# Reordering the TensorE step of the attention pipeline: the first-norm transposes and the score matmuls

A Trainium2 kernel in raw Bass, reviewed for correctness before it was run.

## The reference

~~~python
import numpy as np
import jax
import jax.numpy as jnp
def _softmax(x, axis=-1):
    return jax.nn.softmax(x, axis=axis)
def _gelu(x):
    return jax.nn.gelu(x, approximate=True)
def _silu(x):
    return jax.nn.silu(x)
def _sigmoid(x):
    return jax.nn.sigmoid(x)
def _layernorm(x, axis=-1, eps=1e-05):
    m = jnp.mean(x, axis=axis, keepdims=True)
    v = jnp.var(x, axis=axis, keepdims=True)
    return (x - m) / jnp.sqrt(v + eps)
def _scatter_add(tgt, idx, src, axis=0):
    return tgt.at[idx].add(src)
def _segment_sum(src, seg, n):
    return jax.ops.segment_sum(src, seg, n)
kernel_name = 'mk_rec_standalone_d1_rec_r8_3a41ec'
def setup_inputs(seed: int=0):
    np.random.seed(seed)
    _w = jnp.asarray
    def _rec_inputs():
        import jax
        import jax.numpy as jnp
        _rk = jax.random.key(seed)
        r_x = -0.000392918 + 0.999932 * jax.random.normal(jax.random.fold_in(_rk, 1), (512, 32, 128), jnp.float32)
        r_noise = 0.000227908 + 0.99994 * jax.random.normal(jax.random.fold_in(_rk, 2), (512, 32, 8), jnp.float32)
        return (r_x, r_noise)
    r_x, r_noise = _rec_inputs()
    def _L0_rec_setup():
        import jax, jax.numpy as jnp
        import numpy as np
        NEG_INF = -1e+30
        def _layer_norm(x, w, b, eps=1e-05):
            mu = jnp.mean(x, axis=-1, keepdims=True)
            var = jnp.mean(jnp.square(x - mu), axis=-1, keepdims=True)
            return (x - mu) * jax.lax.rsqrt(var + eps) * w + b
        key = jax.random.key(seed)
        ks = jax.random.split(key, 24)
        B, T, C = (512, 32, 128)
        H, hs = (4, 32)
        E, K = (8, 2)
        Hf = 4 * C
        s = 0.02
        inp = {'x': jax.random.normal(ks[0], (B, T, C), jnp.float32), 'noise': jax.random.normal(ks[1], (B, T, E), jnp.float32), 'ln1_w': jnp.ones((C,), jnp.float32), 'ln1_b': jnp.zeros((C,), jnp.float32), 'ln2_w': jnp.ones((C,), jnp.float32), 'ln2_b': jnp.zeros((C,), jnp.float32), 'Wq': s * jax.random.normal(ks[2], (H, C, hs), jnp.float32), 'Wk': s * jax.random.normal(ks[3], (H, C, hs), jnp.float32), 'Wv': s * jax.random.normal(ks[4], (H, C, hs), jnp.float32), 'Wo': s * jax.random.normal(ks[5], (C, C), jnp.float32), 'bo': jnp.zeros((C,), jnp.float32), 'Wr': s * jax.random.normal(ks[6], (C, E), jnp.float32), 'br': jnp.zeros((E,), jnp.float32), 'Wn': s * jax.random.normal(ks[7], (C, E), jnp.float32), 'bn': jnp.zeros((E,), jnp.float32), 'Wsk': s * jax.random.normal(ks[8], (C, 1), jnp.float32), 'bsk': jnp.zeros((1,), jnp.float32), 'W1': s * jax.random.normal(ks[9], (E, C, Hf), jnp.float32), 'b1': jnp.zeros((E, Hf), jnp.float32), 'W2': s * jax.random.normal(ks[10], (E, Hf, C), jnp.float32), 'b2': jnp.zeros((E, C), jnp.float32), 'top_k': K}
        return inp
    _L0_rec_all = _L0_rec_setup()
    _L0_rec_in = {k: v for k, v in _L0_rec_all.items() if k in ('ln1_w', 'ln1_b', 'ln2_w', 'ln2_b', 'Wq', 'Wk', 'Wv', 'Wo', 'bo', 'Wr', 'br', 'Wn', 'bn', 'Wsk', 'bsk', 'W1', 'b1', 'W2', 'b2')}
    del _L0_rec_all
    return {'r_x': r_x, 'r_noise': r_noise, 'L0_rec_ln1_w': _L0_rec_in['ln1_w'], 'L0_rec_ln1_b': _L0_rec_in['ln1_b'], 'L0_rec_ln2_w': _L0_rec_in['ln2_w'], 'L0_rec_ln2_b': _L0_rec_in['ln2_b'], 'L0_rec_Wq': _L0_rec_in['Wq'], 'L0_rec_Wk': _L0_rec_in['Wk'], 'L0_rec_Wv': _L0_rec_in['Wv'], 'L0_rec_Wo': _L0_rec_in['Wo'], 'L0_rec_bo': _L0_rec_in['bo'], 'L0_rec_Wr': _L0_rec_in['Wr'], 'L0_rec_br': _L0_rec_in['br'], 'L0_rec_Wn': _L0_rec_in['Wn'], 'L0_rec_bn': _L0_rec_in['bn'], 'L0_rec_Wsk': _L0_rec_in['Wsk'], 'L0_rec_bsk': _L0_rec_in['bsk'], 'L0_rec_W1': _L0_rec_in['W1'], 'L0_rec_b1': _L0_rec_in['b1'], 'L0_rec_W2': _L0_rec_in['W2'], 'L0_rec_b2': _L0_rec_in['b2']}
def reference(r_x, r_noise, L0_rec_ln1_w, L0_rec_ln1_b, L0_rec_ln2_w, L0_rec_ln2_b, L0_rec_Wq, L0_rec_Wk, L0_rec_Wv, L0_rec_Wo, L0_rec_bo, L0_rec_Wr, L0_rec_br, L0_rec_Wn, L0_rec_bn, L0_rec_Wsk, L0_rec_bsk, L0_rec_W1, L0_rec_b1, L0_rec_W2, L0_rec_b2):
    import jax
    import jax.numpy as jnp
    def _L0_rec_ref(x, noise, ln1_w, ln1_b, ln2_w, ln2_b, Wq, Wk, Wv, Wo, bo, Wr, br, Wn, bn, Wsk, bsk, W1, b1, W2, b2, top_k):
        import jax, jax.numpy as jnp
        import numpy as np
        NEG_INF = -1e+30
        def _layer_norm(x, w, b, eps=1e-05):
            mu = jnp.mean(x, axis=-1, keepdims=True)
            var = jnp.mean(jnp.square(x - mu), axis=-1, keepdims=True)
            return (x - mu) * jax.lax.rsqrt(var + eps) * w + b
        B, T, C = x.shape
        E = Wr.shape[-1]
        h = _layer_norm(x, ln1_w, ln1_b)
        q = jnp.einsum('btc,hcs->bhts', h, Wq)
        k = jnp.einsum('btc,hcs->bhts', h, Wk)
        v = jnp.einsum('btc,hcs->bhts', h, Wv)
        scale = float(C) ** (-0.5)
        wei = jnp.einsum('bhts,bhus->bhtu', q, k) * scale
        causal = jnp.tril(jnp.ones((T, T), bool))
        wei = jnp.where(causal, wei, NEG_INF)
        wei = jax.nn.softmax(wei, axis=-1)
        attn = jnp.einsum('bhtu,bhus->bhts', wei, v)
        attn = attn.transpose(0, 2, 1, 3).reshape(B, T, C)
        x = x + attn @ Wo + bo
        nx = _layer_norm(x, ln2_w, ln2_b)
        logits = nx @ Wr + br
        noise_logits = nx @ Wn + bn
        noisy = logits + noise * jax.nn.softplus(noise_logits)
        _, idx = jax.lax.top_k(noisy, top_k)
        topmask = jax.nn.one_hot(idx, E, dtype=bool).any(axis=-2)
        router_out = jax.nn.softmax(jnp.where(topmask, noisy, NEG_INF), axis=-1)
        skip_prob = jax.nn.sigmoid(nx @ Wsk + bsk)[..., 0]
        non_skip = skip_prob <= 0.5
        expert_out = jnp.zeros_like(nx)
        for e in range(E):
            fe = jax.nn.relu(nx @ W1[e] + b1[e]) @ W2[e] + b2[e]
            expert_out = expert_out + router_out[..., e:e + 1] * fe
        final = jnp.where(non_skip[..., None], x + expert_out, x)
        return final
    y = _L0_rec_ref(r_x, r_noise, L0_rec_ln1_w, L0_rec_ln1_b, L0_rec_ln2_w, L0_rec_ln2_b, L0_rec_Wq, L0_rec_Wk, L0_rec_Wv, L0_rec_Wo, L0_rec_bo, L0_rec_Wr, L0_rec_br, L0_rec_Wn, L0_rec_bn, L0_rec_Wsk, L0_rec_bsk, L0_rec_W1, L0_rec_b1, L0_rec_W2, L0_rec_b2, 2)
    return y
_drawn_inputs = setup_inputs
def setup_inputs(seed=0):
    import zlib
    import numpy as np
    out = dict(_drawn_inputs(seed))
    spreads = {'L0_rec_ln1_w': (1.0, 0.6),
     'L0_rec_ln1_b': (0.0, 0.8),
     'L0_rec_ln2_w': (1.0, 0.594),
     'L0_rec_ln2_b': (0.0, 0.517),
     'L0_rec_bo': (0.0, 0.1),
     'L0_rec_br': (0.0, 0.41),
     'L0_rec_bn': (0.0, 0.588),
     'L0_rec_b1': (0.0, 0.538),
     'L0_rec_b2': (0.0, 0.1)}
    factors = {'L0_rec_Wq': 8.0,
     'L0_rec_Wk': 8.0,
     'L0_rec_Wv': 2.706,
     'L0_rec_Wo': 2.752,
     'L0_rec_Wn': 3.513}
    for name, (base, spread) in spreads.items():
        noise = np.random.default_rng([zlib.crc32(name.encode()), seed]).standard_normal(out[name].shape)
        drawn = base * np.exp(spread * noise) if base else spread * noise
        out[name] = jnp.asarray(drawn.astype(out[name].dtype))
    for name, factor in factors.items():
        out[name] = (out[name] * factor).astype(out[name].dtype)
    return out
~~~

## The kernel before

This version passed the check below.

Parts that the change does not touch are left out, as marked.

~~~python
from contextlib import ExitStack
import concourse.bass as bass
from concourse import mybir
ALU = mybir.AluOpType
ACT = mybir.ActivationFunctionType
AX = mybir.AxisListType
F32 = mybir.dt.float32
F32R = mybir.dt.float32r
BF16 = mybir.dt.bfloat16
U32 = mybir.dt.uint32
P = 128
EPS = 1e-5
NEG = -1e30
def wait(eng, sem, value):
    if not (isinstance(value, int) and value <= 0):
        eng.wait_ge(sem, value)
def build(nc, x, noise, ln1_w, ln1_b, ln2_w, ln2_b, Wq, Wk, Wv, Wo, bo, Wr, br, Wn, bn, Wsk, bsk,
          W1, b1, W2, b2, out):
    B, T, C = x.shape
    H, _, HS = Wq.shape
    E, _, HF = W1.shape
    K = 2
    N = B * T
    J = 4
    G = J * P
    NG = N // G
    NB = P // T
    CH = HF // P
    MG = K * N // G + E
    ER = N + G
    RW = 132
    LW = 96
    NL = 2 * E + 1
    FAR = 1 << 24
    BLANKS = 5
    SCALE = float(C) ** -0.5
# ... lines 37 to 40 left out
    rows = nc.dram_tensor("expert_rows", [E * ER + BLANKS * G, RW], F32, kind="Internal").ap()
    results = nc.dram_tensor("expert_results", [K * N, C], F32, kind="Internal").ap()
    results_t = results.rearrange("(k n p) c -> p k n c", k=K, p=P)
    wsplit1 = nc.dram_tensor("split_weights1", [E * P, 2 * HF + CH], F32, kind="Internal").ap()
    wsplit2 = nc.dram_tensor("split_weights2", [E * P, 2 * HF + 1], F32, kind="Internal").ap()
    ctx = ExitStack()
    with ctx:
        def sb(name, shape, dt=F32):
            return ctx.enter_context(nc.sbuf_tensor(name, shape, dt))
        def sem(name):
            return ctx.enter_context(nc.semaphore(name))
# ... lines 52 to 91 left out
        shift = sb("shift", [P, 2, J])
        z1 = sb("z1", [P, 2, J, C])
        z2 = sb("z2", [P, 2, J, C])
        hT = sb("hT", [C, G])
# ... lines 96 to 159 left out
        yin = [y.rearrange("p k (j c) -> p k j c", c=C).bitcast(F32) for y in yin]
        half = z1
        fin = z2
        xg = [pay[:, i // 2, i % 2] for i in range(4)]
        yrow = [(z1, z2)[i // 2][:, i % 2] for i in range(4)]
        ps = ctx.enter_context(nc.psum_tensor("ps", [P, 8, 512], F32))
        s_x_in0 = sem("x_in0")
# ... lines 167 to 190 left out
        s_norm_r0 = sem("norm_r0")
        s_z1 = sem("z1_made")
        s_z2 = sem("z2_made")
        s_z1T_made = sem("z1T_made")
        s_hT_made = sem("hT_made")
        s_q_made = sem("q_made")
# ... lines 197 to 211 left out
        s_wo_made = sem("wo_made")
        s_x1_made = sem("x1_made")
        s_z2T_made = sem("z2T_made")
        s_nT_made = sem("nT_made")
# ... lines 216 to 226 left out
        s_table = sem("table")
        s_fill_u = sem("fill_u")
        s_gate_exp = sem("gate_exp")
        s_gate = sem("gate")
        s_pads_out = sem("pads_out")
        s_zeros_set = sem("zeros_set")
        s_results_zeroed = sem("results_zeroed")
        s_e_in0 = sem("e_in0")
        s_e_in1 = sem("e_in1")
        s_e_in2 = sem("e_in2")
        s_e_in3 = sem("e_in3")
        s_w1_in0 = sem("w1_in0")
        s_w1_in1 = sem("w1_in1")
        s_w1_in2 = sem("w1_in2")
        s_w1_in3 = sem("w1_in3")
        s_w2_in0 = sem("w2_in0")
        s_w2_in1 = sem("w2_in1")
        s_w2_in2 = sem("w2_in2")
        s_w2_in3 = sem("w2_in3")
        s_words_kept = sem("words_kept")
        s_xgT_made = sem("xgT_made")
        s_x32_made = sem("x32_made")
        s_x_hi = sem("x_hi")
        s_x_lo = sem("x_lo")
        s_h_made = sem("h_made")
        s_h32_made = sem("h32_made")
        s_h_hi = sem("h_hi")
        s_h_lo = sem("h_lo")
        s_y_part = sem("y_part")
        s_yT_made = sem("yT_made")
        s_yrow_made = sem("yrow_made")
        s_yrow_copied = sem("yrow_copied")
        s_res_out0 = sem("res_out0")
        s_res_out1 = sem("res_out1")
        s_res_out2 = sem("res_out2")
        s_res_out3 = sem("res_out3")
        s_f_in0 = sem("f_in0")
        s_f_in1 = sem("f_in1")
        s_f_in2 = sem("f_in2")
        s_f_in3 = sem("f_in3")
        s_f_half = sem("f_half")
        s_f_made = sem("f_made")
        s_f_out0 = sem("f_out0")
        s_f_out1 = sem("f_out1")
        x_in, sent = [s_x_in0, s_x_in1], [s_sent0, s_sent1]
        w1_in, w2_in = [s_w1_in0, s_w1_in1, s_w1_in2, s_w1_in3], [s_w2_in0, s_w2_in1, s_w2_in2, s_w2_in3]
        e_in = [s_e_in0, s_e_in1, s_e_in2, s_e_in3]
        res_out = [s_res_out0, s_res_out1, s_res_out2, s_res_out3]
        f_in, f_out = [s_f_in0, s_f_in1, s_f_in2, s_f_in3], [s_f_out0, s_f_out1]
        Y_BANKS = (4, 7)
        NORM = 7
        ROUTE = 14
        E1 = E + 1
        BIAS = 6
        SENT = 16 * K * J
        CONSTS = 16 * 11
        TABLE = 16
        pay_u = pay[:].bitcast(U32)
        blank_u = blank[:].bitcast(U32)
        def pair(n, par, per):
            if isinstance(n, int):
                return (n // 2) * per
            return n * (per // 2) - par * (per // 2)
        def quad(n, slot, per):
            if isinstance(n, int):
                return (n // 4) * per
            return n * (per // 4) - slot * (per // 4)
        def blocks(eng, body):
            eng.wait_ge(s_table, TABLE)
            used = eng.value_load(blocks_more[0:1, 0:1], min_val=0, max_val=MG - 4) + 4
            for i in range(4):
                body(i, i)
            with eng.Fori(4, MG - 3, 4) as i:
                with eng.If(i < used):
                    for d in range(4):
                        body(i + d, d)
            return used
        def tiles(a, n):
            return a[:, bass.ds(n * J, J), :]
        def tile(a, n, j):
            return a[:, bass.ds(n * J + j, 1), :]
        def pipeline(eng, step):
            for t in range(-2, 5):
                step(t, t % 2)
            with eng.Fori(5, NG - 4, 2) as t:
                step(t, 1)
                step(t + 1, 0)
            for t in range(NG - 3, NG + 3):
                step(t, t % 2)
        def apart(eng, *waits):
            known = [(q, v if isinstance(v, int) else eng.to_reg(v)) for q, v in waits]
            if not all(isinstance(v, int) for _, v in known):
                eng.wait_ge(s_pool_consts, 1)
            for q, v in known:
                wait(eng, q, v)
        def live(n):
            return not isinstance(n, int) or 0 <= n < NG
        def splits(t):
            at = {**{e - 2: e for e in range(4)}, **{NG - 7 + e: e for e in range(4, E)}}
            return at.get(t) if isinstance(t, int) else None
        def has(i):
            return not isinstance(i, int) or i >= 0
        def upto(n):
            return min(n, NG) if isinstance(n, int) else n
        block = ctx.enter_context(nc.Block())
        @block.sync
        def _(sp):
            def load_x(n, par):
                apart(sp, (s_z1, n - 1))
                sp.dma_start(tiles(xres, n), xt[:, bass.ds(n * J, J), :]).then_inc(x_in[par], 16)
            def zero_results(n):
                sp.dma_start(results[bass.ds(n * K * G, K * G), :].rearrange("(p r) c -> p r c", p=P),
                             zeros[:].unsqueeze(1).to_broadcast([P, K * J, C])).then_inc(s_results_zeroed, 16)
            load_x(0, 0)
            load_x(1, 1)
            sp.dma_start(norm1[:, 0:1], ln1_w.unsqueeze(1)).then_inc(s_consts_in, 16)
            sp.dma_start(norm1[:, 1:2], ln1_b.unsqueeze(1)).then_inc(s_consts_in, 16)
            sp.dma_start(norm2[:, 0:1], ln2_w.unsqueeze(1)).then_inc(s_consts_in, 16)
            sp.dma_start(norm2[:, 1:2], ln2_b.unsqueeze(1)).then_inc(s_consts_in, 16)
            sp.dma_start(wq[:], Wq.rearrange("h c s -> c h s")).then_inc(s_consts_in, 16)
            sp.dma_start(wk[:], Wk.rearrange("h c s -> c h s")).then_inc(s_consts_in, 16)
            sp.dma_start(wv[:], Wv.rearrange("h c s -> c h s")).then_inc(s_consts_in, 16)
            sp.dma_start(wo[:], Wo).then_inc(s_consts_in, 16)
            sp.wait_ge(s_router_zeroed, 1)
            sp.dma_start(wrouter[:, 0:E], Wr).then_inc(s_consts_in, 16)
            sp.dma_start(wrouter[:, E:2 * E], Wn).then_inc(s_consts_in, 16)
            sp.dma_start(wrouter[:, 2 * E:NL], Wsk).then_inc(s_consts_in, 16)
            sp.wait_ge(s_bias_zero, 2)
            sp.dma_start(bias_f[:, LW:LW + C], bo.partition_broadcast(P)).then_inc(s_biases_in, 16)
            sp.dma_start(bias_f[:, 0:E], br.partition_broadcast(P)).then_inc(s_biases_in, 16)
            sp.dma_start(bias_f[:, E:2 * E], bn.partition_broadcast(P)).then_inc(s_biases_in, 16)
            sp.dma_start(bias_f[:, 2 * E:NL], bsk.partition_broadcast(P)).then_inc(s_biases_in, 16)
            sp.dma_start(noise_sb[:], noise_t).then_inc(s_noise_in, 16)
            sp.wait_ge(s_zeros_set, 1)
            with sp.Fori(2, NG - 1, 2) as n:
                load_x(n, 0)
                zero_results(n)
                load_x(n + 1, 1)
                zero_results(n + 1)
            zero_results(0)
            zero_results(1)
            with nc.allow_non_contiguous_dma(reason="a few KB of biases"):
                for e in range(E):
                    sp.dma_start(bias_t[:, e, 0:CH], b1[e].rearrange("(k p) -> p k", p=P)).then_inc(s_biases_in, 16)
                    sp.dma_start(bias_t[:, e, CH:CH + 1], b2[e].unsqueeze(1)).then_inc(s_biases_in, 16)
            sp.wait_ge(s_biases_in, 16 * (4 + 2 * E))
            with nc.allow_non_contiguous_dma(reason="a few KB of biases"):
                sp.dma_start(wsplit1.rearrange("(e p) w -> p e w", p=P)[:, :, 2 * HF:],
                             bias_t[:, :, 0:CH]).then_inc(s_bias_out, 16)
                sp.dma_start(wsplit2.rearrange("(e p) w -> p e w", p=P)[:, :, 2 * HF:],
                             bias_t[:, :, CH:CH + 1]).then_inc(s_bias_out, 16)
            sp.wait_ge(s_blank_word, 1)
            for e in range(BLANKS):
                sp.dma_start(rows[E * ER + e * G:E * ER + (e + 1) * G, :].rearrange("(p j) c -> p j c", j=J),
                             blank[:]).then_inc(s_blank_out, 16)
            sp.wait_ge(s_fill_u, 1)
            for e in range(E):
                first = sp.value_load(fill_u[0:1, e:e + 1], min_val=0, max_val=E * ER - G)
                sp.dma_start(rows[bass.ds(first, G), :].rearrange("(p j) c -> p j c", j=J),
                             blank[:]).then_inc(s_pads_out, 16)
            sp.wait_ge(s_blank_out, 16 * BLANKS)
            sp.wait_ge(s_pads_out, 16 * E)
            sp.wait_ge(s_bias_out, 32)
            sp.wait_ge(s_table, TABLE)
            sp.wait_ge(s_cut_out, 32 * E)
            for q in sent:
                sp.wait_ge(q, SENT * NG // 2)
            def load_block(i, slot):
                row = sp.value_load(rows_at[0:1, bass.ds(i, 1)], min_val=0, max_val=E * ER + (BLANKS - 1) * G)
                at = sp.value_load(weights_at[0:1, bass.ds(i, 1)], min_val=0, max_val=(E - 1) * P)
                apart(sp, (s_x32_made, i - 3),
                          (s_words_kept, i - 3))
                sp.dma_start(xg[slot], rows[bass.ds(row, G), :].rearrange("(p j) c -> p j c", j=J)
                             ).then_inc(e_in[slot], 16)
                apart(sp, (s_yT_made, i - 3))
                sp.dma_start(w1x[:, slot].bitcast(F32), wsplit1[bass.ds(at, P), :]).then_inc(w1_in[slot], 16)
                sp.dma_start(w2x[:, slot].bitcast(F32), wsplit2[bass.ds(at, P), :]).then_inc(w2_in[slot], 16)
            load_block(0, 0)
            used = blocks(sp, lambda i, slot: load_block(i + 1, (slot + 1) % 4))
            apart(sp, *[(q, used * (16 * J // 4)) for q in res_out])
            def load_results(n, slot):
                apart(sp, (s_f_made, n - 3))
                for k in range(K):
                    sp.dma_start(yin[slot][:, k], results_t[:, k, bass.ds(n * J, J), :]).then_inc(f_in[slot], 16)
            for n in range(4):
                load_results(n, n)
            with sp.Fori(4, NG - 3, 4) as n:
                for d in range(4):
                    load_results(n + d, d)
        @block.tensor
        def _(pe):
            def transposes(to, of, ready):
                for j in range(J):
                    m = nc.tensor.transpose(to[:, j * P:(j + 1) * P], of[:, j], ident[:])
                m.then_inc(ready, 1)
            def keep_clock(times):
                for _ in range(times):
                    nc.tensor.matmul(ps[:, 0, 2 * P:4 * P], ones[:], filler[:], start=True, stop=True)
            def step(t, par):
                odd = 1 - par
                n = t
                if live(n):
                    apart(pe, (s_k_copied, n + 1),
                              (s_oT_made, n - 1),
                              (s_s_less, n))
                    keep_clock(8)
                    for h in range(H):
                        nc.tensor.matmul(ps[:, h, 0:P], ident16[:], mask16[:].rearrange("p j t -> p (j t)"),
                                         start=True, stop=False)
                    for j in range(J):
                        for b in range(NB):
                            for h in range(H):
                                at = slice(j * P + b * T, j * P + (b + 1) * T)
                                m = nc.tensor.matmul(ps[b * T:(b + 1) * T, h, j * T:(j + 1) * T],
                                                     qT[h * HS:(h + 1) * HS, at], kT[h * HS:(h + 1) * HS, at],
                                                     start=False, stop=(j == J - 1),
                                                     tile_position=(h * HS, b * T))
                    m.then_inc(s_s_made, 1)
                n = t + 1
                if live(n):
                    pe.wait_ge(s_z1, n + 1)
                    wait(pe, s_x1_made, n - 2)
                    transposes(ps[:, 4, :], z1[:, odd], s_z1T_made)
                n = t + 1
                if live(n):
                    pe.wait_ge(s_hT_made, n + 1)
                    nc.tensor.matmul(ps[:, 4, :], wq[:].rearrange("c h s -> c (h s)"), hT[:],
                                     start=True, stop=True).then_inc(s_q_made, 1)
                    wait(pe, s_nT_made, n - 3)
                    nc.tensor.matmul(ps[:, 6, :], wk[:].rearrange("c h s -> c (h s)"), hT[:],
                                     start=True, stop=True).then_inc(s_k_made, 1)
                n = t - 1
                if live(n):
                    apart(pe, (s_pT_made, n + 1),
                              (s_s_less, upto(n + 2)))
                    for j in range(J):
                        for h in range(H):
                            for b in range(NB):
                                m = nc.tensor.matmul(ps[h * HS:(h + 1) * HS, b, P + j * T:P + (j + 1) * T],
                                                     v_sb[b * T:(b + 1) * T, odd, j, h * HS:(h + 1) * HS],
                                                     pT[b * T:(b + 1) * T, odd, h, j, :], start=True, stop=True,
                                                     tile_position=(b * T, h * HS))
                    m.then_inc(s_o_made, 1)
                n = t - 3
                if live(n):
                    pe.wait_ge(s_route, n * ROUTE + 10)
                    wait(pe, s_route, n * ROUTE)
                    for j in range(J):
                        rank = ps[:, 7, 384 + j * E1:384 + (j + 1) * E1]
                        nc.tensor.matmul(rank, before[:], hot_any[:, j, :], start=True, stop=(j == 0))
                        for i in range(j):
                            nc.tensor.matmul(rank, ones[:], hot_any[:, i, :], start=False, stop=(i == j - 1))
                    for j in range(J):
                        m = nc.tensor.matmul(ps[:, 7, 384 + J * E1:384 + (J + 1) * E1], ones[:], hot_any[:, j, :],
                                             start=(j == 0), stop=(j == J - 1))
                    m.then_inc(s_rank_made, 1)
                n = t - 2
                if live(n):
                    pe.wait_ge(s_z2, n + 1)
                    wait(pe, s_k_copied, upto(n + 4))
                    transposes(ps[:, 6, :], z2[:, par], s_z2T_made)
                n = t + 1
                if live(n):
                    wait(pe, s_v_copied, n)
                    for j in range(J):
                        m = nc.tensor.matmul(ps[:, 5, j * P:(j + 1) * P], hT[:, j * P:(j + 1) * P],
                                             wv[:].rearrange("c h s -> c (h s)"), start=True, stop=True)
                    m.then_inc(s_v_made, 1)
                n = t - 1
                if live(n):
                    pe.wait_ge(s_oT_made, n + 1)
                    wait(pe, s_q_copied, upto(n + 3))
                    nc.tensor.matmul(ps[:, 4, :].rearrange("p (j c) -> p j c", j=J), ones[:],
                                     bias3[:, LW:LW + C].unsqueeze(1).to_broadcast([P, J, C]),
                                     start=True, stop=False)
                    for j in range(J):
                        m = nc.tensor.matmul(ps[:, 4, j * P:(j + 1) * P], oT[:, j].rearrange("c b t -> c (b t)"),
                                             wo[:], start=False, stop=(j == J - 1))
                    m.then_inc(s_wo_made, 1)
                n = t - 2
                if live(n):
                    pe.wait_ge(s_nT_made, n + 1)
                    wait(pe, s_route, n * ROUTE)
                    nc.tensor.matmul(ps[:, 7, 0:J * LW].rearrange("p (j l) -> p j l", j=J), ones[:],
                                     bias3[:, 0:LW].unsqueeze(1).to_broadcast([P, J, LW]),
                                     start=True, stop=False)
                    for j in range(J):
                        m = nc.tensor.matmul(ps[:, 7, j * LW:(j + 1) * LW], nT[:, j * P:(j + 1) * P], wrouter[:],
                                             start=False, stop=(j == J - 1))
                    m.then_inc(s_logits_made, 1)
            pe.wait_ge(s_pool_consts, 1)
            pe.wait_ge(s_consts_in, CONSTS)
            pe.wait_ge(s_mask16, 2)
            pe.wait_ge(s_bias_cut, BIAS)
            pipeline(nc.tensor, step)
            def rows_in(i, slot):
                pe.wait_ge(e_in[slot], quad(i, slot, 16) + 16)
                wait(pe, s_x32_made, i)
                transposes(ps[:, 5, :], xg[slot][:, :, 0:C], s_xgT_made)
            def rows_out(i):
                wait(pe, s_yT_made, i + 1)
                wait(pe, s_yrow_copied, i)
                transposes(ps[:, 6, :], yT[:].rearrange("c (j p) -> c j p", j=J), s_yrow_made)
            def first_layer(i, slot, c):
                par = slot % 2
                w_hi = w1x[:, slot, c * P:(c + 1) * P]
                w_lo = w1x[:, slot, HF + c * P:HF + (c + 1) * P]
                if c == 0:
                    pe.wait_ge(s_x_lo, i + 1)
                    pe.wait_ge(w1_in[slot], quad(i, slot, 16) + 16)
                wait(pe, s_h_hi, (i - 1) * CH + c + 1)
                nc.tensor.matmul(ps[:, c, :], w_hi, xhi[:, par], start=True, stop=False)
                nc.tensor.matmul(ps[:, c, :], w_hi, xlo[:, par], start=False, stop=False)
                nc.tensor.matmul(ps[:, c, :], w_lo, xhi[:, par], start=False, stop=True).then_inc(s_h_made, 1)
            def second_layer(i, slot, c):
                w_hi = w2x[:, slot, c * P:(c + 1) * P]
                w_lo = w2x[:, slot, HF + c * P:HF + (c + 1) * P]
                if c == 0:
                    pe.wait_ge(w2_in[slot], quad(i, slot, 16) + 16)
                    wait(pe, s_yT_made, i - 1)
                pe.wait_ge(s_h_lo, i * CH + c + 1)
                bank = Y_BANKS[slot % 2]
                nc.tensor.matmul(ps[:, bank, :], w_hi, hhi[:, c], start=(c == 0), stop=False)
                nc.tensor.matmul(ps[:, bank, :], w_lo, hhi[:, c], start=False, stop=False)
                nc.tensor.matmul(ps[:, bank, :], w_hi, hlo[:, c], start=False, stop=(c == CH - 1)).then_inc(s_y_part, 1)
            def experts(i, slot):
                for c in range(CH):
                    if has(i - 1):
                        second_layer(i - 1, (slot - 1) % 4, c)
                    first_layer(i, slot, c)
                    if c == 0 and has(i - 2):
                        rows_out(i - 2)
                    if c == 1:
                        rows_in(i + 1, (slot + 1) % 4)
            pe.wait_ge(s_route, NG * ROUTE)
            pe.wait_ge(s_x1_made, NG)
            pe.wait_ge(s_nT_made, NG)
            rows_in(0, 0)
            used = blocks(nc.tensor, experts)
            for c in range(CH):
                second_layer(used - 1, 3, c)
                if c == 0:
                    rows_out(used - 2)
            rows_out(used - 1)
        @block.scalar
        def _(act):
            raw = wraw[:].rearrange("p (w f) -> p w f", w=2)
            def load_raw(e):
                act.dma_start(wraw[:, 0:HF], W1[e]).then_inc(s_raw_in, 16)
                act.dma_start(wraw[:, HF:2 * HF].rearrange("p (k c) -> p k c", c=C),
                              W2[e].rearrange("(k p) c -> p k c", p=P)).then_inc(s_raw_in, 16)
            def norm_rows(z, which, n):
                for j in range(J):
                    m = nc.scalar.activation(z[:, j:j + 1], tile(xres, n, j), ACT.Identity,
                                             bias=shift[:, which, j:j + 1], scale=rstd[:, which, j:j + 1])
                return m
            def step(t, par):
                odd = 1 - par
                if splits(t - 1) is not None:
                    e = splits(t - 1)
                    act.wait_ge(s_cut_low, e + 1)
                    for w, split in enumerate((wsplit1, wsplit2)):
                        act.dma_start(split[e * P:(e + 1) * P, 0:2 * HF], wcut[:, w].bitcast(F32)).then_inc(s_cut_out, 16)
                    if e + 1 < E:
                        load_raw(e + 1)
                which = slice(0 if live(t + 2) else 1, 2 if live(t - 2) else 1)
                if live(t + 2) or live(t - 2):
                    act.wait_ge(s_norm, (t + 2) * NORM + 3)
                    nc.scalar.activation(log_var[:, which], var_eps[:, which], ACT.Ln).then_inc(s_norm_log, 1)
                    act.wait_ge(s_norm_log, t + 3)
                    nc.scalar.activation(rstd0[:, which], log_var[:, which], ACT.Exp, scale=-0.5).then_inc(s_norm_r0, 1)
                n = t - 3
                if live(n):
                    act.wait_ge(s_logits_made, n + 1)
                    logit = ps[:, 7, 0:J * LW].rearrange("p (j l) -> p j l", j=J)
                    nc.scalar.activation(nabs[:], logit[:, :, E:2 * E], ACT.Abs).then_inc(s_noise_abs, 1)
                    act.wait_ge(s_noise_abs, n + 1)
                    nc.scalar.activation(nexp[:], nabs[:], ACT.Exp, scale=-1.0).then_inc(s_noise_exp, 1)
                    act.wait_ge(s_noise_exp, n + 1)
                    nc.scalar.activation(nlog[:], nexp[:], ACT.Ln, bias=one[:]).then_inc(s_noise_log, 1)
                n = t + 1
                if live(n):
                    act.wait_ge(s_z1T_made, n + 1)
                    wait(act, s_v_made, n)
                    nc.scalar.activation(hT[:], ps[:, 4, :], ACT.Identity, bias=norm1[:, 1:2],
                                         scale=norm1[:, 0:1]).then_inc(s_hT_made, 1)
                n = t - 2
                if live(n):
                    act.wait_ge(s_norm, (t + 3) * NORM)
                    wait(act, s_z2T_made, n - 1)
                    norm_rows(z2[:, par], 1, n).then_inc(s_z2, 1)
                n = t + 2
                if live(n):
                    act.wait_ge(s_norm, (t + 3) * NORM)
                    wait(act, s_z1T_made, n - 1)
                    norm_rows(z1[:, par], 0, n).then_inc(s_z1, 1)
                n = t + 1
                if live(n):
                    act.wait_ge(s_q_made, n + 1)
                    wait(act, s_s_made, n)
                    nc.scalar.activation(qT[:], ps[:, 4, :], ACT.Copy).then_inc(s_q_copied, 1)
                    act.wait_ge(s_k_made, n + 1)
                    nc.scalar.activation(kT[:], ps[:, 6, :], ACT.Copy).then_inc(s_k_copied, 1)
                n = t
                if live(n):
                    act.wait_ge(s_s_less, n + 1)
                    wait(act, s_p_norm, n)
                    nc.scalar.activation(probs[:], sc_m[:], ACT.Exp, scale=SCALE).then_inc(s_exp_made, 1)
                n = t - 1
                if live(n):
                    act.wait_ge(s_o_made, n + 1)
                    wait(act, s_wo_made, n)
                    nc.scalar.activation(oT[:], ps[:, 0:NB, P:2 * P].rearrange("c b (j t) -> c j b t", t=T),
                                         ACT.Copy).then_inc(s_oT_made, 1)
                n = t - 2
                if live(n):
                    act.wait_ge(s_z2T_made, n + 1)
                    wait(act, s_logits_made, n)
                    nc.scalar.activation(nT[:], ps[:, 6, :], ACT.Identity, bias=norm2[:, 1:2],
                                         scale=norm2[:, 0:1]).then_inc(s_nT_made, 1)
                n = t + 1
                if live(n):
                    act.wait_ge(s_v_made, n + 1)
                    wait(act, s_o_made, n - 1)
                    nc.scalar.activation(v_sb[:, odd].rearrange("p j c -> p (j c)"), ps[:, 5, :],
                                         ACT.Copy).then_inc(s_v_copied, 1)
                n = t - 2
# ... lines 654 to 696 left out
        def _(dve):
            ev = nc.vector
            def step(t, par):
                odd = 1 - par
                norms = [(w, n) for w, n in ((1, t - 2), (0, t + 2)) if live(n)]
                which = slice(0 if live(t + 2) else 1, 2 if live(t - 2) else 1)
                base = (t + 2) * NORM
                n = t - 2
                if live(n):
                    dve.wait_ge(s_wo_made, n + 1)
                    ev.tensor_tensor(tiles(xres, n), ps[:, 4, :].rearrange("p (j c) -> p j c", j=J), tiles(xres, n),
                                     ALU.add).then_inc(s_x1_made, 1)
                if norms:
                    if live(t + 2):
                        apart(dve, (x_in[par], pair(t + 2, par, 16) + 16))
                        wait(dve, s_z1, t + 2)
                    for w, n in norms[::-1]:
                        if w == 1:
                            apart(dve, (s_x1_made, n + 1))
                            wait(dve, s_z2, n)
                        for j in range(J):
# ... lines 718 to 794 left out
                if live(n):
# ... lines 796 to 803 left out
                    dve.wait_ge(s_route, n * ROUTE + 12)
                    wait(dve, sent[odd], pair(n, odd, SENT))
                    with nc.allow_low_precision(reason="whole numbers below 2**24 + 1"):
                        ev.tensor_reduce(rows_of[:, odd].rearrange("p (k j) -> p k j", k=K), rowhot[:], AX.X,
                                         ALU.add).then_inc(s_route, 1)
                n = t
# ... lines 810 to 937 left out
        def _(pool):
# ... lines 939 to 976 left out
            def step(t, par):
                odd = 1 - par
                n = t - 3
                if live(n):
                    apart(pool, (sent[odd], pair(n, odd, SENT)),
                                (s_token_next, n + 1))
                    g.tensor_copy(pay_u[:, odd, :, :, C], token[:]).then_inc(s_word_made, 1)
                    apart(pool, (s_word_made, n + 1))
                    g.tensor_scalar(token[:], token[:], float(G), None, ALU.add).then_inc(s_token_next, 1)
                    apart(pool, (s_route, n * ROUTE + ROUTE),
                                (s_pay_made, n + 1))
                    for k in range(K):
                        for j in range(J):
                            g.indirect_dma_start(rows, bass.IndirectOffsetOnAxis(
                                ap=rows_of[:, odd, k * J + j:k * J + j + 1], axis=0),
                                pay[:, odd, k, j, :], None, bounds_check=E * ER - 1,
                                oob_is_err=False).then_inc(sent[odd], 16)
            pool.wait_ge(s_pay_zeroed, 1)
            pipeline(nc.gpsimd, step)
# ... lines 996 to 1009 left out
_INS = ['r_x', 'r_noise', 'L0_rec_ln1_w', 'L0_rec_ln1_b', 'L0_rec_ln2_w', 'L0_rec_ln2_b', 'L0_rec_Wq', 'L0_rec_Wk',
        'L0_rec_Wv', 'L0_rec_Wo', 'L0_rec_bo', 'L0_rec_Wr', 'L0_rec_br', 'L0_rec_Wn', 'L0_rec_bn', 'L0_rec_Wsk',
        'L0_rec_bsk', 'L0_rec_W1', 'L0_rec_b1', 'L0_rec_W2', 'L0_rec_b2']
def kernel(**inputs):
# ... lines 1014 to 1019 left out
    for name in _INS:
        a = _np.ascontiguousarray(inputs[name])
        arrays[f"in_{name}"] = a
        args.append(nc.dram_tensor(f"in_{name}", a.shape, _mybir.dt.from_np(a.dtype), kind="ExternalInput").ap())
    out = nc.dram_tensor("out_0", inputs['r_x'].shape, _mybir.dt.float32, kind="ExternalOutput").ap()
# ... lines 1025 to 1028 left out
~~~

## The change

The kernel runs a software pipeline over 32 groups of 512 tokens, in which each TensorE step works on several groups at once. The change issues the transposes of the next group's normalised rows (`z1`) at the head of the step, ahead of the current group's score matmuls. ScalarE can then build `hT` while TensorE computes scores, so the Q and K projections that follow find their operand ready. The waits inside each block are kept as they were.

~~~diff
--- before.py
+++ after.py
@@ -423,8 +423,13 @@
                 for _ in range(times):
                     nc.tensor.matmul(ps[:, 0, 2 * P:4 * P], ones[:], filler[:], start=True, stop=True)
             def step(t, par):
                 odd = 1 - par
+                n = t + 1
+                if live(n):
+                    pe.wait_ge(s_z1, n + 1)
+                    wait(pe, s_x1_made, n - 2)
+                    transposes(ps[:, 4, :], z1[:, odd], s_z1T_made)
                 n = t
                 if live(n):
                     apart(pe, (s_k_copied, n + 1),
                               (s_oT_made, n - 1),
@@ -441,13 +446,8 @@
                                                      qT[h * HS:(h + 1) * HS, at], kT[h * HS:(h + 1) * HS, at],
                                                      start=False, stop=(j == J - 1),
                                                      tile_position=(h * HS, b * T))
                     m.then_inc(s_s_made, 1)
-                n = t + 1
-                if live(n):
-                    pe.wait_ge(s_z1, n + 1)
-                    wait(pe, s_x1_made, n - 2)
-                    transposes(ps[:, 4, :], z1[:, odd], s_z1T_made)
                 n = t + 1
                 if live(n):
                     pe.wait_ge(s_hT_made, n + 1)
                     nc.tensor.matmul(ps[:, 4, :], wq[:].rearrange("c h s -> c (h s)"), hT[:],
~~~

## The check

The check is the build for the chip, then a run in the instruction-level simulator with its race detector on. The run must end, and the outputs must be finite and agree with the reference within bounds. The ways it can end:

A. it passes
B. a data race: two accesses to the same memory (SBUF, PSUM or DRAM) that nothing orders, a PSUM bank conflict among them
C. a semaphore race: a wait that different increments can meet, or an increment or clear that is not ordered with a wait and can change what the wait sees
D. deadlock or hang: instructions wait on each other for ever, whether the build finds the cycle, the simulator stops, or the run times out
E. NaN or inf turns up in an output or on the way
F. wrong values: finite, but they differ from the reference by more than the check allows
G. a read of memory that was never written or still holds another tile's data, or an access out of bounds
H. the build refuses the kernel: no space, an operand or instruction that the hardware rules do not allow, or a check of the builder such as low-precision accumulation
I. the chip stops the program with an error

## The review, before the run

The move touches PSUM bank 4, which three stages share within a step. TensorE writes z1T and ScalarE reads it into `hT`. TensorE then writes q and ScalarE reads it into `qT`. Last, TensorE writes the Wo product and VectorE adds it into `xres`. Every handover needs a semaphore.

**Bank 4, z1T write against the qT read (least trusted).** The transposes of group n wait only on `pe.wait_ge(s_z1, n + 1)` and `wait(pe, s_x1_made, n - 2)`. Neither names `s_q_copied`. In the old order the score block came first, and its `(s_k_copied, n + 1)` at step t meant that k of group t was copied. ScalarE copies q before k in program order, so q of group t had left bank 4 as well. The moved block now runs before that wait.

Steady state, t >= 2: Wo of group t-2 ran in step t-1 behind `wait(pe, s_q_copied, upto(n + 3))`, which is `s_q_copied >= t+1`. So q of group t is out. `s_x1_made >= t-1` covers VectorE's read of that Wo product. This is safe.

Step t = 0: the transposes are for n = 1.
- The waits are `s_z1 >= 2` and `s_x1_made >= -1`. The helper `wait` drops any value <= 0.
- Wo in step -1 would be group -2, which is not live, so no `s_q_copied` wait has run.
- After q of group 0, TensorE issues k (its `s_nT_made` wait is at -3, dropped) and v (its `s_v_copied` wait is at 0, dropped). Then it reaches the transposes.
- In ScalarE's step -1 the order is `hT` of group 0, `norm_rows(z1[:, par], 0, n).then_inc(s_z1, 1)` for group 1, then the `qT` copy of group 0. So `s_z1 >= 2` fires before the copy and cannot imply it.

The write of `ps[:, 4, :]` by `transposes` and the read in `nc.scalar.activation(qT[:], ps[:, 4, :], ACT.Copy)` are therefore unordered.

Step t = 1 repeats this for n = 2. `s_x1_made >= 0` is dropped, Wo of group -1 was not live, and `s_z1 >= 3` precedes the `qT` copy of group 1. The only live wait after q of group 1 is `s_v_copied >= 1`, which was signalled at the end of ScalarE's step -1.

The k and v matmuls may delay the write past the copy in a given timing, but delay is not order. The Trainium skill's PSUM page says the hardware does not arbitrate a TensorE write against a ScalarE access in the same bank and quadrant. It raises a collision, and the read may return wrong data. If the write lands first, `qT` of group 0 would hold transposed z1 of group 1.

**Checked and found safe.**
- Bank 4, z1T against `hT`: q waits `s_hT_made >= n+1`.
- `hT` overwrite: ScalarE waits `s_v_made >= n`, and v is TensorE's last reader of the previous `hT`.
- `qT` and `kT` overwrite: the copies follow `wait(act, s_s_made, n)`, so the previous scores have finished.
- Banks 0-3: `keep_clock` and the scores stay behind `s_s_less` and `s_oT_made`, unchanged. Bank 6 is unchanged.
- `z1` halves: ScalarE waits `s_z1T_made >= n-1` before reusing a half. The earlier increment still follows the last transpose.
- Counts: each semaphore gets the same number of increments per step, and no threshold changed.
- Deadlock: z1 of group t+1 comes from ScalarE's step t-1. x1 of group t-2 sits at the head of VectorE's step t and needs only Wo from TensorE's step t-1. No cycle appears.
- Shapes, dtypes and accumulation flags are untouched. The transposes cover the whole bank, and q restarts it with `start=True`.

The fault lies in the pipeline's fill, where the Wo stage is not yet live to supply the missing order.

Chances: A 7%, B 86%, C 1%, D 1%, E 1%, F 2%, G 1%, H 0.5%, I 0.5%.

Forecast: B

## The result

The version failed with a data race.

~~~text
PsumBankConflict: PSUM bank conflict (core 0): Activation READ(ps) and the earlier PE WRITE(ps) both use PSUM bank 4, partitions 0-31, and nothing orders them: the earlier instruction is PE instruction #14 and engine Activation is only synchronized with PE instructions through #5. Two engines may not access one 2048-byte PSUM bank within the same 32-partition quadrant at the same time, reads included and whether or not their bytes overlap (here partitions 0-127 on PE and 0-127 on Activation): the bank is one single-ported RAM per partition and the hardware does not arbitrate. On trn2 the NEFF runs to completion and NRT reports TRAINIUM_NC_ERROR_TYPE_PSUM_COLLISION (NRT_EXEC_COMPLETED_WITH_ERR, code 1004), a colliding read can return corrupted data and a colliding Activation or DVE write is mostly dropped; measured for every pairing of a PE write, an Activation read or write and a DVE read or write in one block, clean across quadrants and across banks. Order the two with a semaphore wait, or put them on different banks. (neuron-cc's scheduler fences such pairs, in a pass concourse does not run; Tile serializes the accesses to each PSUM bank.)
Prior Instruction I-772 :  PE Matmult out=[dt.float32@ps_set+2432:[[4096, 128], [1, 128]]] in=[dt.float32@ident_set:[[128, 128], [1, 128]], dt.float32@z1_set+896:[[1024, 128], [1, 128]]] start_tensor_calc=True stop_tensor_calc=True is_transpose=True tile_size=(128, 128) tile_position=(0, 0)  update:S[z1T_made]++1
Current Instruction I-3262 : ACT Activation wait:S[q_made]>=1 out=[dt.float32@qT_set:[[512, 128], [1, 512]]] in=[dt.float32@ps_set+2048:[[4096, 128], [1, 512]], 0, 1, 0] func=ActivationFunctionType.Copy  update:S[q_copied]++1
~~~

## The repair

A later version passed the same check. Against the failing version:

~~~diff
--- before.py
+++ after.py
@@ -422,18 +422,19 @@
             def keep_clock(times):
                 for _ in range(times):
                     nc.tensor.matmul(ps[:, 0, 2 * P:4 * P], ones[:], filler[:], start=True, stop=True)
             def step(t, par):
                 odd = 1 - par
                 n = t + 1
                 if live(n):
                     pe.wait_ge(s_z1, n + 1)
                     wait(pe, s_x1_made, n - 2)
+                    wait(pe, s_q_copied, n)
                     transposes(ps[:, 4, :], z1[:, odd], s_z1T_made)
                 n = t
                 if live(n):
                     apart(pe, (s_k_copied, n + 1),
                               (s_oT_made, n - 1),
                               (s_s_less, n))
                     keep_clock(8)
                     for h in range(H):
                         nc.tensor.matmul(ps[:, h, 0:P], ident16[:], mask16[:].rearrange("p j t -> p (j t)"),
~~~

## Why

The fault is the new place of the `z1` transposes in TensorE's step, with waits that were enough only at the old place. `transposes(ps[:, 4, :], z1[:, odd], s_z1T_made)` overwrites PSUM bank 4, where q of the previous group sits until ScalarE copies it into `qT`. Its two waits name `s_z1` and `s_x1_made`, and at steps 0 and 1 neither stands for that copy.

Before the change the score block came first. Its `(s_k_copied, n + 1)` implied the q copy, because ScalarE issues the `qT` copy before the `kT` copy. The move put the transposes ahead of that wait.

The numbers in the message can be counted out. In step -2 TensorE has nothing live. In step -1 only group 0 is live: four transposes (#1 to #4), the q matmul (#5), the k matmul (#6) and four v matmuls (#7 to #10). Step 0 now opens with the transposes of group 1, #11 to #14.

The operands agree. `z1_set+896` is 7 × 128, which is half 1, tile j = 3. `ps_set+2432` is 4 × 512 + 384, the last quarter of bank 4.

The other party carries `wait:S[q_made]>=1`, so it is the `qT` copy of group 0. That wait synchronizes ScalarE with TensorE through #5, as the message says.

Nothing orders the pair in the other direction. At step 0, n = 1, so `wait(pe, s_x1_made, n - 2)` has the value -1 and `wait` drops it. `pe.wait_ge(s_z1, n + 1)` asks for 2. ScalarE's step -1 raises `s_z1` to 2 at `norm_rows(z1[:, par], 0, n).then_inc(s_z1, 1)`, which stands before the `qT` copy in code order. The Wo stage, which carries `wait(pe, s_q_copied, upto(n + 3))`, is not live in step -1.

By the code, step 1 has the same hole for group 2 (not run: the check stopped at the first conflict). From step 2 on, the Wo stage of the step before has already waited for `s_q_copied >= t + 1`, so the hole is limited to the fill of the pipeline.

The repair adds one line, `wait(pe, s_q_copied, n)`, before the transposes. With n = 1 it waits for the copy of group 0, and with n = 2 for that of group 1. With n = 0 it is dropped, and there is no earlier q. From step 2 on it asks for t + 1, which the Wo stage has already secured, so it adds no new order there.

This is a cure and not a silencing. The wait is on the increment of the very read that the transposes would overwrite, so both the bank conflict and the loss of q are excluded. It closes no cycle: the copy it awaits is in ScalarE's step t-1, and that copy's own waits name q and scores that TensorE issued in step t-1. The passing run agrees. The reordering itself stays in the repaired version; what it lacked was this wait.

The message calls the transpose the earlier access. It does not settle whether `qT` actually received wrong values in the simulator, since the run stopped there. Nor does anything above show whether the reordering gains time once the wait is in.

## On a chip

The fault could do harm on a chip. By the Trainium skill's page "PSUM — Partial Sum Buffer", a TensorE write that meets a ScalarE read in the same bank and quadrant raises a collision error and the read mostly returns wrong data; by the code, transposes that finish before the copy leave `z1` of the next group in `qT`. Whether a given chip run hits either timing is not shown.

## The review in hindsight

The review named the fault, the bank, the two instructions and the letter. The deciding step was to ask what the old position had supplied. It found that `(s_k_copied, n + 1)` in the score block had covered the `qT` copy through ScalarE's program order, and that the transposes' own waits never mentioned q.

It then did not stop at the steady state, where `wait(pe, s_q_copied, upto(n + 3))` in the Wo stage makes the move safe. It put in t = 0 and t = 1, saw `wait(pe, s_x1_made, n - 2)` drop out at values of zero or less, and saw that the Wo stage was not live. It also read ScalarE's step -1 in code order, which showed that `s_z1` reaches 2 before the `qT` copy and so cannot imply it.

The tool's message is the t = 0 case of that argument. No real flaw shows in the review.

## What to carry to other kernels

When a block moves earlier in an engine's stream, list the waits it jumped over and ask which buffer hazards they closed only by implication; each such hazard needs an order that still holds at the new place, for example a wait in the moved block on the access itself. In a software pipeline, check the first trips with real numbers, because stages that are not live and waits with values of zero or less supply no order there, even where the steady state is safe. Treat a PSUM bank shared by several stages as a chain of handovers, and check that each new write is ordered after every read of the previous content.
